# Factorisation-machine kernel: sum-of-squares term moved from TensorE to per-row norms on VectorE, with prepared gather indices, double-buffered weights and a delayed final add

A Trainium2 kernel in raw Bass, reviewed for correctness before it was run.

## The reference

~~~python
import numpy as np
import jax
import jax.numpy as jnp
def _softmax(x, axis=-1):
    return jax.nn.softmax(x, axis=axis)
def _gelu(x):
    return jax.nn.gelu(x, approximate=True)
def _silu(x):
    return jax.nn.silu(x)
def _sigmoid(x):
    return jax.nn.sigmoid(x)
def _layernorm(x, axis=-1, eps=1e-05):
    m = jnp.mean(x, axis=axis, keepdims=True)
    v = jnp.var(x, axis=axis, keepdims=True)
    return (x - m) / jnp.sqrt(v + eps)
def _scatter_add(tgt, idx, src, axis=0):
    return tgt.at[idx].add(src)
def _segment_sum(src, seg, n):
    return jax.ops.segment_sum(src, seg, n)
kernel_name = 'mk_rec_standalone_d1_rec_r8_ffe0c0'
def setup_inputs(seed: int=0):
    np.random.seed(seed)
    _w = jnp.asarray
    def _rec_inputs():
        import jax
        import jax.numpy as jnp
        _rk = jax.random.key(seed)
        r_xv = -9.80646e-05 + 1.00041 * jax.random.normal(jax.random.fold_in(_rk, 1), (2048, 32), jnp.float32)
        r_xi = jnp.stack([jax.random.randint(jax.random.fold_in(jax.random.fold_in(_rk, 2), 0), (2048,), 0, 1250, jnp.int32), jax.random.randint(jax.random.fold_in(jax.random.fold_in(_rk, 2), 1), (2048,), 0, 1250, jnp.int32), jax.random.randint(jax.random.fold_in(jax.random.fold_in(_rk, 2), 2), (2048,), 0, 1250, jnp.int32), jax.random.randint(jax.random.fold_in(jax.random.fold_in(_rk, 2), 3), (2048,), 3, 1250, jnp.int32), jax.random.randint(jax.random.fold_in(jax.random.fold_in(_rk, 2), 4), (2048,), 0, 1250, jnp.int32), jax.random.randint(jax.random.fold_in(jax.random.fold_in(_rk, 2), 5), (2048,), 0, 1250, jnp.int32), jax.random.randint(jax.random.fold_in(jax.random.fold_in(_rk, 2), 6), (2048,), 0, 1250, jnp.int32), jax.random.randint(jax.random.fold_in(jax.random.fold_in(_rk, 2), 7), (2048,), 0, 1250, jnp.int32), jax.random.randint(jax.random.fold_in(jax.random.fold_in(_rk, 2), 8), (2048,), 0, 1250, jnp.int32), jax.random.randint(jax.random.fold_in(jax.random.fold_in(_rk, 2), 9), (2048,), 0, 1250, jnp.int32), jax.random.randint(jax.random.fold_in(jax.random.fold_in(_rk, 2), 10), (2048,), 1, 1250, jnp.int32), jax.random.randint(jax.random.fold_in(jax.random.fold_in(_rk, 2), 11), (2048,), 1, 1250, jnp.int32), jax.random.randint(jax.random.fold_in(jax.random.fold_in(_rk, 2), 12), (2048,), 0, 9999, jnp.int32), jax.random.randint(jax.random.fold_in(jax.random.fold_in(_rk, 2), 13), (2048,), 0, 1250, jnp.int32), jax.random.randint(jax.random.fold_in(jax.random.fold_in(_rk, 2), 14), (2048,), 0, 1250, jnp.int32), jax.random.randint(jax.random.fold_in(jax.random.fold_in(_rk, 2), 15), (2048,), 2, 1250, jnp.int32), jax.random.randint(jax.random.fold_in(jax.random.fold_in(_rk, 2), 16), (2048,), 0, 1250, jnp.int32), jax.random.randint(jax.random.fold_in(jax.random.fold_in(_rk, 2), 17), (2048,), 0, 1250, jnp.int32), jax.random.randint(jax.random.fold_in(jax.random.fold_in(_rk, 2), 18), (2048,), 0, 1250, jnp.int32), jax.random.randint(jax.random.fold_in(jax.random.fold_in(_rk, 2), 19), (2048,), 0, 1250, jnp.int32), jax.random.randint(jax.random.fold_in(jax.random.fold_in(_rk, 2), 20), (2048,), 0, 1250, jnp.int32), jax.random.randint(jax.random.fold_in(jax.random.fold_in(_rk, 2), 21), (2048,), 0, 1250, jnp.int32), jax.random.randint(jax.random.fold_in(jax.random.fold_in(_rk, 2), 22), (2048,), 0, 1250, jnp.int32), jax.random.randint(jax.random.fold_in(jax.random.fold_in(_rk, 2), 23), (2048,), 0, 1250, jnp.int32), jax.random.randint(jax.random.fold_in(jax.random.fold_in(_rk, 2), 24), (2048,), 0, 1250, jnp.int32), jax.random.randint(jax.random.fold_in(jax.random.fold_in(_rk, 2), 25), (2048,), 1, 1250, jnp.int32), jax.random.randint(jax.random.fold_in(jax.random.fold_in(_rk, 2), 26), (2048,), 1, 1250, jnp.int32), jax.random.randint(jax.random.fold_in(jax.random.fold_in(_rk, 2), 27), (2048,), 2, 9999, jnp.int32), jax.random.randint(jax.random.fold_in(jax.random.fold_in(_rk, 2), 28), (2048,), 0, 1250, jnp.int32), jax.random.randint(jax.random.fold_in(jax.random.fold_in(_rk, 2), 29), (2048,), 0, 1250, jnp.int32), jax.random.randint(jax.random.fold_in(jax.random.fold_in(_rk, 2), 30), (2048,), 1, 1250, jnp.int32), jax.random.randint(jax.random.fold_in(jax.random.fold_in(_rk, 2), 31), (2048,), 0, 1250, jnp.int32)], axis=1)
        return (r_xv, r_xi)
    r_xv, r_xi = _rec_inputs()
    def _L0_rec_setup():
        import jax, jax.numpy as jnp
        import numpy as np
        F = 32
        V = 1250
        D = 496
        H = 1024
        OUT = 1
        B = 2048
        key = jax.random.key(seed)
        ks = jax.random.split(key, 8)
        xv = jax.random.normal(ks[0], (B, F), dtype=jnp.float32)
        xi = jax.random.randint(ks[1], (B, F), 0, V, dtype=jnp.int64)
        emb = jax.random.normal(ks[2], (F, V, D), dtype=jnp.float32) * 0.05
        W1 = jax.random.normal(ks[3], (F, H), dtype=jnp.float32) * (1.0 / np.sqrt(F))
        b1 = jax.random.normal(ks[4], (H,), dtype=jnp.float32) * 0.01
        W2 = jax.random.normal(ks[5], (H + D, OUT), dtype=jnp.float32) * (1.0 / np.sqrt(H + D))
        b2 = jax.random.normal(ks[6], (OUT,), dtype=jnp.float32) * 0.01
        return {'xv': xv, 'xi': xi, 'emb': emb, 'W1': W1, 'b1': b1, 'W2': W2, 'b2': b2}
    _L0_rec_all = _L0_rec_setup()
    _L0_rec_in = {k: v for k, v in _L0_rec_all.items() if k in ('emb', 'W1', 'b1', 'W2', 'b2')}
    del _L0_rec_all
    return {'r_xv': r_xv, 'r_xi': r_xi, 'L0_rec_emb': _L0_rec_in['emb'], 'L0_rec_W1': _L0_rec_in['W1'], 'L0_rec_b1': _L0_rec_in['b1'], 'L0_rec_W2': _L0_rec_in['W2'], 'L0_rec_b2': _L0_rec_in['b2']}
def reference(r_xv, r_xi, L0_rec_emb, L0_rec_W1, L0_rec_b1, L0_rec_W2, L0_rec_b2):
    import jax
    import jax.numpy as jnp
    def _L0_rec_ref(xv, xi, emb, W1, b1, W2, b2):
        import jax, jax.numpy as jnp
        import numpy as np
        F = 32
        V = 1250
        D = 496
        H = 1024
        OUT = 1
        B = 2048
        gathered = jax.vmap(lambda table, idx: table[idx], in_axes=(0, 1), out_axes=1)(emb, xi)
        e = gathered * xv[:, :, None]
        s = jnp.sum(e, axis=1)
        qi = 0.5 * (s * s - jnp.sum(e * e, axis=1))
        h = jax.nn.relu(xv @ W1 + b1)
        x = jnp.concatenate([qi, h], axis=1)
        return x @ W2 + b2
    y = _L0_rec_ref(r_xv, r_xi, L0_rec_emb, L0_rec_W1, L0_rec_b1, L0_rec_W2, L0_rec_b2)
    return y
_drawn_inputs = setup_inputs
def setup_inputs(seed=0):
    import zlib
    import numpy as np
    out = dict(_drawn_inputs(seed))
    spreads = {}
    factors = {'L0_rec_b1': 6.749}
    for name, (base, spread) in spreads.items():
        noise = np.random.default_rng([zlib.crc32(name.encode()), seed]).standard_normal(out[name].shape)
        drawn = base * np.exp(spread * noise) if base else spread * noise
        out[name] = jnp.asarray(drawn.astype(out[name].dtype))
    for name, factor in factors.items():
        out[name] = (out[name] * factor).astype(out[name].dtype)
    return out
~~~

## The kernel before

This version passed the check below.

~~~python
from contextlib import ExitStack
import concourse.bass as bass
from concourse import mybir
ALU = mybir.AluOpType
ACT = mybir.ActivationFunctionType
F32 = mybir.dt.float32
I32 = mybir.dt.int32
P = 128
GROUPS = 4
COLS = P // GROUPS
def fm_kernel(nc, index, value, value_t, emb, w1, b1, w2, b2, out):
    fields, batch = value_t.shape
    rows, dim = emb.shape
    vocab = rows // fields
    hidden = w1.shape[1]
    per = P // fields
    blocks = batch // P
    quads = P // (GROUPS * per)
    gathers = index.shape[1]
    in_block = quads * GROUPS
    halves = hidden // 512
    squares_ring = 4
    pair_arrived = 16 * GROUPS // 2
    assert per * quads == COLS and gathers == blocks * in_block and dim <= 512
    with ExitStack() as ctx:
        def sb(name, shape, dt=F32):
            return ctx.enter_context(nc.sbuf_tensor(name, shape, dt))
        def psum(name, shape):
            return ctx.enter_context(nc.psum_tensor(name, shape, F32))
        def sem(name):
            return ctx.enter_context(nc.semaphore(name))
        index_raw = sb("index_raw", [P, gathers], I32)
        index_wrap = sb("index_wrap", [P, gathers + in_block])
        values = sb("values", [P, 2, gathers + in_block])
        first_row = sb("first_row", [P, 1])
        last_row = sb("last_row", [P, 1])
        own_row = sb("own_row", [P, per])
        index_now = sb("index_now", [P, quads, GROUPS], I32)
        weights = sb("weights", [P, 2, quads, GROUPS, COLS])
        gathered = sb("gathered", [P, quads, GROUPS, dim])
        squares = sb("squares", [P, squares_ring, GROUPS, dim])
        weighted = sb("weighted", [P, 2 + halves, 512])
        w2_all = sb("w2_all", [P, dim + hidden])
        w1_b1 = sb("w1_b1", [fields + 1, hidden])
        value_rows = sb("value_rows", [fields + 1, batch])
        value_now = sb("value_now", [fields + 1, P])
        parts = sb("parts", [P, 3 + halves])
        y = sb("y", [P, blocks])
        sum_ps = psum("sum_ps", [P, 512])
        squares_ps = psum("squares_ps", [P, 512])
        sum_squared = psum("sum_squared", [P, 512])
        hidden_ps = psum("hidden_ps", [P, halves, 512])
        first_loaded = sem("first_loaded")
        index_loaded = sem("index_loaded")
        values_loaded = sem("values_loaded")
        w1_loaded = sem("w1_loaded")
        w2_loaded = sem("w2_loaded")
        rows_known = sem("rows_known")
        setup = sem("setup")
        index_ready = sem("index_ready")
        weights_ready = sem("weights_ready")
        fetched = [[sem(f"fetched{s}_{half}") for half in range(2)] for s in range(quads)]
        quad_issued = sem("quad_issued")
        squared = sem("squared")
        summed = sem("summed")
        quad_done = sem("quad_done")
        sum_squared_ready = sem("sum_squared_ready")
        sum_squared_used = sem("sum_squared_used")
        squares_used = sem("squares_used")
        value_now_ready = sem("value_now_ready")
        hidden_ready = sem("hidden_ready")
        hidden_used = sem("hidden_used")
        y_ready = sem("y_ready")
        stored = sem("stored")
        block = ctx.enter_context(nc.Block())
        @block.sync
        def _(sp):
            sp.dma_start(index_raw[:, 0:in_block], index[:, 0:in_block]).then_inc(first_loaded, 16)
            sp.dma_start(values[:, 0, 0:gathers], value).then_inc(values_loaded, 16)
            sp.dma_start(index_raw[:, in_block:gathers], index[:, in_block:]
                         ).then_inc(index_loaded, 16)
            sp.dma_start(w2_all[:], w2.rearrange("n o -> o n").to_broadcast([P, dim + hidden])
                         ).then_inc(w2_loaded, 16)
            sp.dma_start(parts[:, 2 + halves:], b2.to_broadcast([P, 1])).then_inc(w2_loaded, 16)
            by_block = out.rearrange("(c p) o -> p (c o)", p=P)
            with sp.Fori(0, blocks) as i:
                sp.wait_ge(y_ready, i + 2)
                sp.dma_start(by_block[:, bass.ds(i, 1)], y[:, bass.ds(i, 1)]).then_inc(stored, 16)
            sp.wait_ge(stored, 16 * blocks)
        @block.gpsimd
        def _(pool):
            for b in range(per):
                nc.gpsimd.iota(first_row[b * fields:(b + 1) * fields, :], [[0, 1]], base=0,
                               channel_multiplier=vocab,
                               allow_small_or_imprecise_dtypes=True).then_inc(rows_known, 1)
            with pool.Fori(0, blocks) as i:
                for s in range(quads):
                    pool.wait_ge(index_ready, i * quads + (s + 1))
                    pool.sem_inc(quad_issued, 1)
                    for j in range(GROUPS):
                        nc.gpsimd.indirect_dma_start(
                            out=gathered[:, s, j, :], out_offset=None, in_=emb,
                            in_offset=bass.IndirectOffsetOnAxis(ap=index_now[:, s, j:j + 1], axis=0),
                        ).then_inc(fetched[s][j // 2], 16)
        @block.scalar
        def _(act):
            act.dma_start(w1_b1[0:fields, :], w1).then_inc(w1_loaded, 16)
            act.dma_start(w1_b1[fields:fields + 1, :], b1).then_inc(w1_loaded, 16)
            act.dma_start(value_rows[0:fields, :], value_t).then_inc(w1_loaded, 16)
            with act.Fori(0, blocks) as i:
                for s in range(quads):
                    act.wait_ge(quad_done, i * quads + (s + 1))
                    for half in range(2):
                        pair = slice(2 * half, 2 * half + 2)
                        act.wait_ge(fetched[s][half], i * pair_arrived + pair_arrived)
                        nc.scalar.activation(squares[:, s % squares_ring, pair],
                                             gathered[:, s, pair], ACT.Square).then_inc(squared, 1)
                act.wait_ge(summed, i + 1)
                act.wait_ge(sum_squared_used, i + 1)
                nc.scalar.activation(sum_squared[:, 0:dim], sum_ps[:, 0:dim],
                                     ACT.Square).then_inc(sum_squared_ready, 1)
        @block.tensor
        def _(pe):
            def sum_fields(s, which, source, bank):
                for j in range(GROUPS):
                    last = nc.tensor.matmul(bank[j * COLS:(j + 1) * COLS, 0:dim],
                                            weights[:, which, s, j, :], source[:, j, :],
                                            start=(s == 0), stop=(s == quads - 1),
                                            tile_position=(0, j * COLS))
                return last
            def sum_squares(i, s):
                pe.wait_ge(squared, i * (2 * quads) + 2 * (s + 1))
                if s == 0:
                    pe.wait_ge(squares_used, i + 1)
                last = sum_fields(s, 1, squares[:, s % squares_ring], squares_ps)
                last.then_inc(quad_done, 1)
            pe.wait_ge(w1_loaded, 48)
            with pe.Fori(0, blocks) as i:
                for s in range(quads):
                    pe.wait_ge(weights_ready, i * quads + (s + 1))
                    for half in range(2):
                        pe.wait_ge(fetched[s][half], i * pair_arrived + pair_arrived)
                    if s == 0:
                        pe.wait_ge(sum_squared_ready, i + 1)
                    last = sum_fields(s, 0, gathered[:, s], sum_ps)
                    if s == quads - 1:
                        last.then_inc(summed, 1)
                    sum_squares(i, s)
                    if s == quads // 2:
                        pe.wait_ge(value_now_ready, i + 1)
                        pe.wait_ge(hidden_used, i * halves + halves)
                        for h in range(halves):
                            last = nc.tensor.matmul(hidden_ps[:, h, :], value_now[:],
                                                    w1_b1[:, h * 512:(h + 1) * 512],
                                                    start=True, stop=True)
                        last.then_inc(hidden_ready, 1)
        @block.vector
        def _(dve):
            def at(i, s):
                return bass.ds(i * in_block + s * GROUPS, GROUPS)
            def refill_index(i, s):
                nc.vector.tensor_scalar(index_now[:, s, :], index_wrap[:, at(i, s)], first_row[:],
                                        last_row[:], ALU.max, ALU.min).then_inc(index_ready, 1)
            def refill_weights(i, s):
                nc.vector.tensor_tensor(
                    weights[:, :, s, :, s * per:(s + 1) * per],
                    values[:, :, at(i, s)].unsqueeze(3).to_broadcast([P, 2, GROUPS, per]),
                    own_row[:].unsqueeze(1).unsqueeze(1).to_broadcast([P, 2, GROUPS, per]),
                    ALU.mult).then_inc(weights_ready, 1)
            done = [0]
            def step(instruction):
                done[0] += 1
                instruction.then_inc(setup, 1)
                dve.wait_ge(setup, done[0])
            def wrap(columns):
                step(nc.vector.tensor_scalar(index_wrap[:, columns], index_raw[:, columns], 0.0,
                                             float(vocab), ALU.is_lt, ALU.mult))
                step(nc.vector.scalar_tensor_tensor(
                    index_wrap[:, columns], index_wrap[:, columns], first_row[:],
                    index_raw[:, columns], ALU.add, ALU.add))
            dve.wait_ge(rows_known, per)
            step(nc.vector.tensor_scalar(last_row[:], first_row[:], float(vocab - 1), None, ALU.add))
            dve.wait_ge(first_loaded, 16)
            wrap(slice(0, in_block))
            for s in range(quads):
                refill_index(0, s)
            nc.vector.memset(weights[:], 0.0)
            nc.vector.memset(index_wrap[:, gathers:], 0.0)
            nc.vector.memset(values[:, :, gathers:], 0.0)
            step(nc.vector.memset(own_row[:], 0.0))
            dve.sem_inc(quad_done, squares_ring)
            dve.sem_inc(sum_squared_ready, 1)
            dve.sem_inc(sum_squared_used, 1)
            dve.sem_inc(squares_used, 1)
            dve.sem_inc(hidden_used, halves)
            dve.sem_inc(y_ready, 1)
            for b in range(per):
                nc.vector.memset(own_row[b * fields:(b + 1) * fields, b:b + 1], 1.0)
            dve.wait_ge(values_loaded, 16)
            step(nc.vector.tensor_tensor(values[:, 1, 0:gathers], values[:, 0, 0:gathers],
                                         values[:, 0, 0:gathers], ALU.mult))
            for s in range(quads):
                refill_weights(0, s)
            dve.wait_ge(index_loaded, 16)
            wrap(slice(in_block, gathers))
            step(nc.vector.memset(value_rows[fields:fields + 1, :], 1.0))
            dve.wait_ge(w1_loaded, 48)
            dve.wait_ge(w2_loaded, 32)
            with dve.Fori(0, blocks) as i:
                for s in range(quads):
                    dve.wait_ge(quad_done, i * quads + (squares_ring + s + 1))
                    if s == quads - 1:
                        nc.vector.scalar_tensor_tensor(
                            weighted[:, 1, 0:dim], squares_ps[:, 0:dim], -0.5, w2_all[:, 0:dim],
                            ALU.mult, ALU.mult, accum_out=parts[:, 1:2]).then_inc(squares_used, 1)
                        dve.wait_ge(hidden_used, i * halves + 2 * halves)
                        dve.wait_ge(sum_squared_used, i + 2)
                        dve.wait_ge(squares_used, i + 2)
                        nc.vector.tensor_reduce(y[:, bass.ds(i, 1)], parts[:],
                                                mybir.AxisListType.X, ALU.add).then_inc(y_ready, 1)
                    refill_index(i + 1, s)
                    refill_weights(i + 1, s)
                    if s == 0:
                        nc.vector.tensor_copy(value_now[:], value_rows[:, bass.ds(i * P, P)]
                                              ).then_inc(value_now_ready, 1)
                    if s == quads // 2 + 1:
                        dve.wait_ge(hidden_ready, i + 1)
                        dve.wait_ge(hidden_used, i * halves + halves)
                        dve.wait_ge(y_ready, i + 1)
                        for h in range(halves):
                            nc.vector.scalar_tensor_tensor(
                                weighted[:, 2 + h, :], hidden_ps[:, h, :], 0.0,
                                w2_all[:, dim + h * 512:dim + (h + 1) * 512], ALU.max, ALU.mult,
                                accum_out=parts[:, 2 + h:3 + h]).then_inc(hidden_used, 1)
                    if s == quads - 2:
                        dve.wait_ge(sum_squared_ready, i + 2)
                        nc.vector.scalar_tensor_tensor(
                            weighted[:, 0, 0:dim], sum_squared[:, 0:dim], 0.5, w2_all[:, 0:dim],
                            ALU.mult, ALU.mult, accum_out=parts[:, 0:1]
                        ).then_inc(sum_squared_used, 1)
def kernel(r_xv, r_xi, L0_rec_emb, L0_rec_W1, L0_rec_b1, L0_rec_W2, L0_rec_b2):
    import numpy as np
    import concourse.bacc as bacc
    from concourse.bass_utils import run_bass_kernel_spmd
    batch, fields = r_xv.shape
    per = P // fields
    quads = COLS // per
    def by_gather(a):
        a = np.asarray(a).reshape(batch // P, GROUPS, quads, per, fields)
        return np.ascontiguousarray(a.transpose(3, 4, 0, 2, 1).reshape(P, -1))
    emb = np.asarray(L0_rec_emb)
    arrays = {
        "index": by_gather(r_xi),
        "value": by_gather(r_xv),
        "value_t": np.ascontiguousarray(np.asarray(r_xv).T),
        "emb": emb.reshape(-1, emb.shape[2]),
        "w1": np.asarray(L0_rec_W1),
        "b1": np.asarray(L0_rec_b1).reshape(1, -1),
        "w2": np.asarray(L0_rec_W2),
        "b2": np.asarray(L0_rec_b2).reshape(1, 1),
    }
    nc = bacc.Bacc("TRN2", target_bir_lowering=False, num_devices=1)
    args = [nc.dram_tensor(n, a.shape, mybir.dt.from_np(a.dtype), kind="ExternalInput").ap()
            for n, a in arrays.items()]
    out = nc.dram_tensor("out", (batch, 1), F32, kind="ExternalOutput").ap()
    fm_kernel(nc, *args, out)
    return run_bass_kernel_spmd(nc, [arrays], core_ids=[0]).results[0]["out"]
~~~

## The change

The change takes the second set of selection matmuls off TensorE. ScalarE squares the gathered rows into PSUM. VectorE reduces each squared row against the output weights to one norm per gathered row, and one small matmul with a ones vector sums the scaled norms over fields. All gather indices are computed once up front, so GpSimd can refill a slot as soon as ScalarE and TensorE have read it. Weights are double-buffered by block parity, and the final add for a block is done during the next block.

~~~diff
--- before.py
+++ after.py
@@ -18,10 +18,10 @@
     quads = P // (GROUPS * per)
     gathers = index.shape[1]
     in_block = quads * GROUPS
     halves = hidden // 512
-    squares_ring = 4
-    pair_arrived = 16 * GROUPS // 2
+    pairs = 2
+    pair_arrived = 16 * GROUPS // pairs
     assert per * quads == COLS and gathers == blocks * in_block and dim <= 512
     with ExitStack() as ctx:
         def sb(name, shape, dt=F32):
             return ctx.enter_context(nc.sbuf_tensor(name, shape, dt))
@@ -29,28 +29,33 @@
             return ctx.enter_context(nc.psum_tensor(name, shape, F32))
         def sem(name):
             return ctx.enter_context(nc.semaphore(name))
         index_raw = sb("index_raw", [P, gathers], I32)
-        index_wrap = sb("index_wrap", [P, gathers + in_block])
+        index_wrap = sb("index_wrap", [P, gathers])
+        index_rows = sb("index_rows", [P, gathers], I32)
         values = sb("values", [P, 2, gathers + in_block])
         first_row = sb("first_row", [P, 1])
         last_row = sb("last_row", [P, 1])
         own_row = sb("own_row", [P, per])
-        index_now = sb("index_now", [P, quads, GROUPS], I32)
+        ones = sb("ones", [P, 1])
         weights = sb("weights", [P, 2, quads, GROUPS, COLS])
         gathered = sb("gathered", [P, quads, GROUPS, dim])
-        squares = sb("squares", [P, squares_ring, GROUPS, dim])
-        weighted = sb("weighted", [P, 2 + halves, 512])
+        weighted = sb("weighted", [P, 512])
         w2_all = sb("w2_all", [P, dim + hidden])
         w1_b1 = sb("w1_b1", [fields + 1, hidden])
         value_rows = sb("value_rows", [fields + 1, batch])
         value_now = sb("value_now", [fields + 1, P])
-        parts = sb("parts", [P, 3 + halves])
-        y = sb("y", [P, blocks])
+        sum_squared = sb("sum_squared", [P, 512])
+        norms = sb("norms", [P, quads, GROUPS])
+        norms_scaled = sb("norms_scaled", [P, quads, GROUPS])
+        norms_spread = sb("norms_spread", [P, GROUPS, quads, per])
+        parts = sb("parts", [P, 2 + halves])
+        partial = sb("partial", [P, 1])
+        y = sb("y", [P, blocks + 1])
+        squares = psum("squares", [P, GROUPS, 512])
         sum_ps = psum("sum_ps", [P, 512])
-        squares_ps = psum("squares_ps", [P, 512])
-        sum_squared = psum("sum_squared", [P, 512])
         hidden_ps = psum("hidden_ps", [P, halves, 512])
+        norm_ps = psum("norm_ps", [P, 512])
         first_loaded = sem("first_loaded")
         index_loaded = sem("index_loaded")
         values_loaded = sem("values_loaded")
         w1_loaded = sem("w1_loaded")
@@ -58,19 +63,21 @@
         rows_known = sem("rows_known")
         setup = sem("setup")
         index_ready = sem("index_ready")
         weights_ready = sem("weights_ready")
-        fetched = [[sem(f"fetched{s}_{half}") for half in range(2)] for s in range(quads)]
-        quad_issued = sem("quad_issued")
+        fetched = [[sem(f"fetched{s}_{half}") for half in range(pairs)] for s in range(quads)]
         squared = sem("squared")
+        normed = sem("normed")
         summed = sem("summed")
-        quad_done = sem("quad_done")
         sum_squared_ready = sem("sum_squared_ready")
         sum_squared_used = sem("sum_squared_used")
-        squares_used = sem("squares_used")
         value_now_ready = sem("value_now_ready")
         hidden_ready = sem("hidden_ready")
         hidden_used = sem("hidden_used")
+        scaled = sem("scaled")
+        spread_ready = sem("spread_ready")
+        norm_ready = sem("norm_ready")
+        partial_ready = sem("partial_ready")
         y_ready = sem("y_ready")
         stored = sem("stored")
         block = ctx.enter_context(nc.Block())
         @block.sync
@@ -80,165 +87,184 @@
             sp.dma_start(index_raw[:, in_block:gathers], index[:, in_block:]
                          ).then_inc(index_loaded, 16)
             sp.dma_start(w2_all[:], w2.rearrange("n o -> o n").to_broadcast([P, dim + hidden])
                          ).then_inc(w2_loaded, 16)
-            sp.dma_start(parts[:, 2 + halves:], b2.to_broadcast([P, 1])).then_inc(w2_loaded, 16)
+            sp.dma_start(parts[:, 1 + halves:], b2.to_broadcast([P, 1])).then_inc(w2_loaded, 16)
             by_block = out.rearrange("(c p) o -> p (c o)", p=P)
             with sp.Fori(0, blocks) as i:
                 sp.wait_ge(y_ready, i + 2)
-                sp.dma_start(by_block[:, bass.ds(i, 1)], y[:, bass.ds(i, 1)]).then_inc(stored, 16)
+                sp.dma_start(by_block[:, bass.ds(i, 1)], y[:, bass.ds(i + 1, 1)]).then_inc(stored, 16)
             sp.wait_ge(stored, 16 * blocks)
         @block.gpsimd
         def _(pool):
             for b in range(per):
                 nc.gpsimd.iota(first_row[b * fields:(b + 1) * fields, :], [[0, 1]], base=0,
                                channel_multiplier=vocab,
                                allow_small_or_imprecise_dtypes=True).then_inc(rows_known, 1)
-            with pool.Fori(0, blocks) as i:
+            for i in range(blocks):
+                if i < 2:
+                    pool.wait_ge(index_ready, i + 1)
                 for s in range(quads):
-                    pool.wait_ge(index_ready, i * quads + (s + 1))
-                    pool.sem_inc(quad_issued, 1)
+                    if i > 0:
+                        pool.wait_ge(squared, ((i - 1) * quads + s + 1) * pairs)
+                        pool.wait_ge(summed, (i - 1) * quads + s + 1)
                     for j in range(GROUPS):
+                        g = i * in_block + s * GROUPS + j
                         nc.gpsimd.indirect_dma_start(
                             out=gathered[:, s, j, :], out_offset=None, in_=emb,
-                            in_offset=bass.IndirectOffsetOnAxis(ap=index_now[:, s, j:j + 1], axis=0),
-                        ).then_inc(fetched[s][j // 2], 16)
+                            in_offset=bass.IndirectOffsetOnAxis(ap=index_rows[:, g:g + 1], axis=0),
+                        ).then_inc(fetched[s][j // pairs], 16)
         @block.scalar
         def _(act):
             act.dma_start(w1_b1[0:fields, :], w1).then_inc(w1_loaded, 16)
             act.dma_start(w1_b1[fields:fields + 1, :], b1).then_inc(w1_loaded, 16)
             act.dma_start(value_rows[0:fields, :], value_t).then_inc(w1_loaded, 16)
             with act.Fori(0, blocks) as i:
                 for s in range(quads):
-                    act.wait_ge(quad_done, i * quads + (s + 1))
-                    for half in range(2):
-                        pair = slice(2 * half, 2 * half + 2)
+                    for half in range(pairs):
+                        pair = slice(pairs * half, pairs * half + pairs)
                         act.wait_ge(fetched[s][half], i * pair_arrived + pair_arrived)
-                        nc.scalar.activation(squares[:, s % squares_ring, pair],
+                        act.wait_ge(normed, i * in_block + (s * GROUPS + pairs * (half + 1)))
+                        nc.scalar.activation(squares[:, pair, 0:dim],
                                              gathered[:, s, pair], ACT.Square).then_inc(squared, 1)
-                act.wait_ge(summed, i + 1)
+                act.wait_ge(summed, i * quads + quads)
                 act.wait_ge(sum_squared_used, i + 1)
                 nc.scalar.activation(sum_squared[:, 0:dim], sum_ps[:, 0:dim],
                                      ACT.Square).then_inc(sum_squared_ready, 1)
         @block.tensor
         def _(pe):
-            def sum_fields(s, which, source, bank):
-                for j in range(GROUPS):
-                    last = nc.tensor.matmul(bank[j * COLS:(j + 1) * COLS, 0:dim],
-                                            weights[:, which, s, j, :], source[:, j, :],
-                                            start=(s == 0), stop=(s == quads - 1),
-                                            tile_position=(0, j * COLS))
-                return last
-            def sum_squares(i, s):
-                pe.wait_ge(squared, i * (2 * quads) + 2 * (s + 1))
-                if s == 0:
-                    pe.wait_ge(squares_used, i + 1)
-                last = sum_fields(s, 1, squares[:, s % squares_ring], squares_ps)
-                last.then_inc(quad_done, 1)
+            def sum_norms(k):
+                pe.wait_ge(spread_ready, k)
+                pe.wait_ge(partial_ready, k)
+                nc.tensor.matmul(norm_ps[:, 0:1], norms_spread[:], ones[:], start=True, stop=True
+                                 ).then_inc(norm_ready, 1)
             pe.wait_ge(w1_loaded, 48)
-            with pe.Fori(0, blocks) as i:
-                for s in range(quads):
-                    pe.wait_ge(weights_ready, i * quads + (s + 1))
-                    for half in range(2):
-                        pe.wait_ge(fetched[s][half], i * pair_arrived + pair_arrived)
-                    if s == 0:
-                        pe.wait_ge(sum_squared_ready, i + 1)
-                    last = sum_fields(s, 0, gathered[:, s], sum_ps)
-                    if s == quads - 1:
+            with pe.Fori(0, blocks // 2) as pair_of_blocks:
+                for parity in range(2):
+                    i = pair_of_blocks * 2 + parity
+                    pe.wait_ge(weights_ready, i + 1)
+                    pe.wait_ge(sum_squared_ready, i + 1)
+                    for s in range(quads):
+                        for half in range(pairs):
+                            pe.wait_ge(fetched[s][half], i * pair_arrived + pair_arrived)
+                        for j in range(GROUPS):
+                            last = nc.tensor.matmul(sum_ps[j * COLS:(j + 1) * COLS, 0:dim],
+                                                    weights[:, parity, s, j, :], gathered[:, s, j, :],
+                                                    start=(s == 0), stop=(s == quads - 1),
+                                                    tile_position=(0, j * COLS))
                         last.then_inc(summed, 1)
-                    sum_squares(i, s)
-                    if s == quads // 2:
-                        pe.wait_ge(value_now_ready, i + 1)
-                        pe.wait_ge(hidden_used, i * halves + halves)
-                        for h in range(halves):
-                            last = nc.tensor.matmul(hidden_ps[:, h, :], value_now[:],
-                                                    w1_b1[:, h * 512:(h + 1) * 512],
-                                                    start=True, stop=True)
-                        last.then_inc(hidden_ready, 1)
+                        if s == 0:
+                            sum_norms(i + 1)
+                        if s == 2:
+                            pe.wait_ge(value_now_ready, i + 1)
+                            pe.wait_ge(hidden_used, i * halves + halves)
+                            for h in range(halves):
+                                last = nc.tensor.matmul(hidden_ps[:, h, :], value_now[:],
+                                                        w1_b1[:, h * 512:(h + 1) * 512],
+                                                        start=True, stop=True)
+                            last.then_inc(hidden_ready, 1)
+            sum_norms(blocks + 1)
         @block.vector
         def _(dve):
-            def at(i, s):
-                return bass.ds(i * in_block + s * GROUPS, GROUPS)
-            def refill_index(i, s):
-                nc.vector.tensor_scalar(index_now[:, s, :], index_wrap[:, at(i, s)], first_row[:],
-                                        last_row[:], ALU.max, ALU.min).then_inc(index_ready, 1)
-            def refill_weights(i, s):
-                nc.vector.tensor_tensor(
-                    weights[:, :, s, :, s * per:(s + 1) * per],
-                    values[:, :, at(i, s)].unsqueeze(3).to_broadcast([P, 2, GROUPS, per]),
-                    own_row[:].unsqueeze(1).unsqueeze(1).to_broadcast([P, 2, GROUPS, per]),
-                    ALU.mult).then_inc(weights_ready, 1)
             done = [0]
             def step(instruction):
                 done[0] += 1
                 instruction.then_inc(setup, 1)
                 dve.wait_ge(setup, done[0])
-            def wrap(columns):
+            def rows_of(columns):
                 step(nc.vector.tensor_scalar(index_wrap[:, columns], index_raw[:, columns], 0.0,
                                              float(vocab), ALU.is_lt, ALU.mult))
                 step(nc.vector.scalar_tensor_tensor(
                     index_wrap[:, columns], index_wrap[:, columns], first_row[:],
                     index_raw[:, columns], ALU.add, ALU.add))
+                nc.vector.tensor_scalar(index_rows[:, columns], index_wrap[:, columns], first_row[:],
+                                        last_row[:], ALU.max, ALU.min).then_inc(index_ready, 1)
+            def refill_weights(i, parity):
+                for s in range(quads):
+                    last = nc.vector.tensor_tensor(
+                        weights[:, parity, s, :, s * per:(s + 1) * per],
+                        values[:, 0, bass.ds(i * in_block + s * GROUPS, GROUPS)
+                               ].unsqueeze(2).to_broadcast([P, GROUPS, per]),
+                        own_row[:].unsqueeze(1).to_broadcast([P, GROUPS, per]), ALU.mult)
+                last.then_inc(weights_ready, 1)
+            def finish(k):
+                dve.wait_ge(norm_ready, k + 1)
+                nc.vector.tensor_tensor(y[:, bass.ds(k, 1)], partial[:], norm_ps[:, 0:1], ALU.add
+                                        ).then_inc(y_ready, 1)
             dve.wait_ge(rows_known, per)
             step(nc.vector.tensor_scalar(last_row[:], first_row[:], float(vocab - 1), None, ALU.add))
             dve.wait_ge(first_loaded, 16)
-            wrap(slice(0, in_block))
-            for s in range(quads):
-                refill_index(0, s)
+            rows_of(slice(0, in_block))
             nc.vector.memset(weights[:], 0.0)
-            nc.vector.memset(index_wrap[:, gathers:], 0.0)
             nc.vector.memset(values[:, :, gathers:], 0.0)
+            nc.vector.memset(ones[:], 1.0)
+            nc.vector.memset(partial[:], 0.0)
+            nc.vector.memset(norms_spread[:], 0.0)
             step(nc.vector.memset(own_row[:], 0.0))
-            dve.sem_inc(quad_done, squares_ring)
+            dve.sem_inc(normed, GROUPS)
             dve.sem_inc(sum_squared_ready, 1)
             dve.sem_inc(sum_squared_used, 1)
-            dve.sem_inc(squares_used, 1)
             dve.sem_inc(hidden_used, halves)
-            dve.sem_inc(y_ready, 1)
+            dve.sem_inc(spread_ready, 1)
+            dve.sem_inc(partial_ready, 1)
             for b in range(per):
-                nc.vector.memset(own_row[b * fields:(b + 1) * fields, b:b + 1], 1.0)
+                last = nc.vector.memset(own_row[b * fields:(b + 1) * fields, b:b + 1], 1.0)
+            step(last)
             dve.wait_ge(values_loaded, 16)
+            refill_weights(0, 0)
             step(nc.vector.tensor_tensor(values[:, 1, 0:gathers], values[:, 0, 0:gathers],
                                          values[:, 0, 0:gathers], ALU.mult))
-            for s in range(quads):
-                refill_weights(0, s)
             dve.wait_ge(index_loaded, 16)
-            wrap(slice(in_block, gathers))
+            rows_of(slice(in_block, gathers))
+            dve.wait_ge(w1_loaded, 48)
             step(nc.vector.memset(value_rows[fields:fields + 1, :], 1.0))
-            dve.wait_ge(w1_loaded, 48)
             dve.wait_ge(w2_loaded, 32)
-            with dve.Fori(0, blocks) as i:
-                for s in range(quads):
-                    dve.wait_ge(quad_done, i * quads + (squares_ring + s + 1))
-                    if s == quads - 1:
-                        nc.vector.scalar_tensor_tensor(
-                            weighted[:, 1, 0:dim], squares_ps[:, 0:dim], -0.5, w2_all[:, 0:dim],
-                            ALU.mult, ALU.mult, accum_out=parts[:, 1:2]).then_inc(squares_used, 1)
-                        dve.wait_ge(hidden_used, i * halves + 2 * halves)
-                        dve.wait_ge(sum_squared_used, i + 2)
-                        dve.wait_ge(squares_used, i + 2)
-                        nc.vector.tensor_reduce(y[:, bass.ds(i, 1)], parts[:],
-                                                mybir.AxisListType.X, ALU.add).then_inc(y_ready, 1)
-                    refill_index(i + 1, s)
-                    refill_weights(i + 1, s)
-                    if s == 0:
-                        nc.vector.tensor_copy(value_now[:], value_rows[:, bass.ds(i * P, P)]
-                                              ).then_inc(value_now_ready, 1)
-                    if s == quads // 2 + 1:
-                        dve.wait_ge(hidden_ready, i + 1)
-                        dve.wait_ge(hidden_used, i * halves + halves)
-                        dve.wait_ge(y_ready, i + 1)
-                        for h in range(halves):
+            with dve.Fori(0, blocks // 2) as pair_of_blocks:
+                for parity in range(2):
+                    i = pair_of_blocks * 2 + parity
+                    nc.vector.tensor_copy(value_now[:], value_rows[:, bass.ds(i * P, P)]
+                                          ).then_inc(value_now_ready, 1)
+                    for s in range(quads):
+                        for j in range(GROUPS):
+                            if j % pairs == 0:
+                                dve.wait_ge(squared, i * (quads * pairs) + (s * pairs + j // pairs + 1))
                             nc.vector.scalar_tensor_tensor(
-                                weighted[:, 2 + h, :], hidden_ps[:, h, :], 0.0,
-                                w2_all[:, dim + h * 512:dim + (h + 1) * 512], ALU.max, ALU.mult,
-                                accum_out=parts[:, 2 + h:3 + h]).then_inc(hidden_used, 1)
-                    if s == quads - 2:
-                        dve.wait_ge(sum_squared_ready, i + 2)
-                        nc.vector.scalar_tensor_tensor(
-                            weighted[:, 0, 0:dim], sum_squared[:, 0:dim], 0.5, w2_all[:, 0:dim],
-                            ALU.mult, ALU.mult, accum_out=parts[:, 0:1]
-                        ).then_inc(sum_squared_used, 1)
+                                weighted[:, 0:dim], squares[:, j, 0:dim], -0.5, w2_all[:, 0:dim],
+                                ALU.mult, ALU.mult, accum_out=norms[:, s, j:j + 1]).then_inc(normed, 1)
+                        if s == 1:
+                            finish(i)
+                        if s == 3:
+                            dve.wait_ge(summed, i * quads + 1)
+                            refill_weights(i + 1, 1 - parity)
+                        if s == 4:
+                            dve.wait_ge(hidden_ready, i + 1)
+                            for h in range(halves):
+                                nc.vector.scalar_tensor_tensor(
+                                    weighted[:], hidden_ps[:, h, :], 0.0,
+                                    w2_all[:, dim + h * 512:dim + (h + 1) * 512], ALU.max, ALU.mult,
+                                    accum_out=parts[:, 1 + h:2 + h]).then_inc(hidden_used, 1)
+                    dve.wait_ge(normed, i * in_block + (in_block + GROUPS))
+                    nc.vector.tensor_tensor(
+                        norms_scaled[:].rearrange("p s j -> p (s j)"),
+                        norms[:].rearrange("p s j -> p (s j)"),
+                        values[:, 1, bass.ds(i * in_block, in_block)], ALU.mult).then_inc(scaled, 1)
+                    dve.wait_ge(scaled, i + 1)
+                    nc.vector.tensor_tensor(
+                        norms_spread[:],
+                        norms_scaled[:].rearrange("p s j -> p j s").unsqueeze(3).to_broadcast(
+                            [P, GROUPS, quads, per]),
+                        own_row[:].unsqueeze(1).unsqueeze(1).to_broadcast([P, GROUPS, quads, per]),
+                        ALU.mult).then_inc(spread_ready, 1)
+                    dve.wait_ge(sum_squared_ready, i + 2)
+                    nc.vector.scalar_tensor_tensor(
+                        weighted[:, 0:dim], sum_squared[:, 0:dim], 0.5, w2_all[:, 0:dim],
+                        ALU.mult, ALU.mult, accum_out=parts[:, 0:1]).then_inc(sum_squared_used, 1)
+                    dve.wait_ge(sum_squared_used, i + 2)
+                    dve.wait_ge(hidden_used, i * halves + 2 * halves)
+                    nc.vector.tensor_reduce(partial[:], parts[:], mybir.AxisListType.X, ALU.add
+                                            ).then_inc(partial_ready, 1)
+            dve.wait_ge(partial_ready, blocks + 1)
+            finish(blocks)
 def kernel(r_xv, r_xi, L0_rec_emb, L0_rec_W1, L0_rec_b1, L0_rec_W2, L0_rec_b2):
     import numpy as np
     import concourse.bacc as bacc
     from concourse.bass_utils import run_bass_kernel_spmd
~~~

## The check

The check is the build for the chip, then a run in the instruction-level simulator with its race detector on. The run must end, and the outputs must be finite and agree with the reference within bounds. The ways it can end:

A. it passes
B. a data race: two accesses to the same memory (SBUF, PSUM or DRAM) that nothing orders, a PSUM bank conflict among them
C. a semaphore race: a wait that different increments can meet, or an increment or clear that is not ordered with a wait and can change what the wait sees
D. deadlock or hang: instructions wait on each other for ever, whether the build finds the cycle, the simulator stops, or the run times out
E. NaN or inf turns up in an output or on the way
F. wrong values: finite, but they differ from the reference by more than the check allows
G. a read of memory that was never written or still holds another tile's data, or an access out of bounds
H. the build refuses the kernel: no space, an operand or instruction that the hardware rules do not allow, or a check of the builder such as low-precision accumulation
I. the chip stops the program with an error

## The review, before the run

Sizes: `per` 4, `quads` 8, `blocks` 16, `in_block` 32, `gathers` 512, `halves` 2, `pair_arrived` 32.

**Space.** PSUM is `squares` 4 + `sum_ps` 1 + `hidden_ps` 2 + `norm_ps` 1 = 8 banks, exactly full. SBUF is about 105 KB per partition. Both fit.

**Gathers.** A slot is refilled only after `squared >= ((i-1)*quads+s+1)*pairs` and `summed >= (i-1)*quads+s+1`. Both readers are therefore done and have passed their `fetched` waits. Two DMAs of 16 give 32 per trip, matching `i * pair_arrived + pair_arrived`. `index_ready` reaches 1 and then 2, and GpSimd waits for both. Safe.

**`squares` banks.** `normed` starts at 4. For s=1, half 0, ScalarE waits for 6, so VectorE has finished j=0 and j=1 of s=0. VectorE waits for `squared` per pair. ScalarE and VectorE are always on different bank pairs. Safe.

**`sum_ps`, `sum_squared`, `hidden_ps`.** These are closed by `summed`, `sum_squared_ready`, `sum_squared_used`, `hidden_ready` and `hidden_used`, with initial credits 1, 1 and 2 on `sum_squared_ready`, `sum_squared_used` and `hidden_used`.

**Weights parity.** `refill_weights(i + 1, 1 - parity)` follows `summed >= i*quads+1`, so block i-1 has left that half. `weights_ready` is 1 before the loop and i+2 after block i. The last refill reads columns 512 to 543, which are zeroed.

**Norm path.**
- `finish(i)` waits for `norm_ready >= i+1`, so TensorE has read `norms_spread` before VectorE rewrites it.
- TensorE's wait on `partial_ready` also orders the write of `partial` before its read in `finish`.
- `norm_ps` is rewritten only after a `spread_ready` that follows `finish`.
- `norms` and `norms_scaled` have self-waits on `normed` and `scaled`.
- `parts` is covered by `sum_squared_used` and `hidden_used` before the reduce, and by the next `finish` before it is rewritten.

**Output.** `y` has 17 columns and column 0 is a dummy of zeros. `finish(16)` brings `y_ready` to 17, which is SP's last wait. `spread_ready` and `partial_ready` also end at 17. No wait cycle was found.

**Layout and numerics.** `norms_spread` column j*32+s*4+b equals the output partition of `sum_ps`. The value columns are s*4+j, as in `norms`. The sum is fp32 throughout. No unwritten read was found. The stationary operand `norms_spread[:]` has three free dimensions, and one ScalarE write spans two banks. Both look legal, with a small build risk.

**Least trusted: `weighted`.** Before, it was `[P, 2 + halves, 512]`, with one slot per reduction and waits between reuses. Now it is `[P, 512]`, and every reduction writes the same bytes.

Within one quad, `if j % pairs == 0` places a wait only before j=0 and j=2. Ops j=0 and j=1 write `weighted[:, 0:dim]` back to back with nothing between them. The wait before j=2 is on ScalarE's second square, which needed only older norms. For s=1 that square waits for `normed >= 8`, which is the initial 4 plus the four ops of s=0. It says nothing about j=1 of s=1.

The two `hidden_ps` reductions on `weighted[:]` also have no wait between them. The `sum_squared` reduction is preceded by a wait on `normed`, which does order it.

The values in `weighted` are never read, so results cannot go wrong through it. The ordering is still only VectorE program order. The Trainium skill's VectorE page reports that the drain between two such ops does not make a same-engine read-after-write safe without a semaphore. It does not measure write-after-write. Elsewhere this kernel has a wait where VectorE touches its own bytes again: a self-wait, as in `step(...)`, `normed` and `scaled`, or a wait on TensorE, as in `finish`.

The unsynchronised `sum_ps` accumulation on TensorE passed before, so some same-engine overwrites are accepted. That may be specific to matmuls. If the detector wants a semaphore between two VectorE writes, the first pair, j=0 and j=1 of block 0, is reported.

Chances: A 37, B 52, C 2, D 2, E 1, F 2, G 1, H 3, I 0.

Forecast: B

## The result

The version failed with a data race.

~~~text
RaceCondition: Single-core race (core 0)
WRITE(weighted) without proper synchronization with prior op WRITE(weighted) which is DVE instruction #29, but this WRITE is only synchronized with DVE instructions through #27.
Prior Instruction I-2184 : DVE TensorScalarPtr wait:S[squared]>=R[DVE_tmp_2181] out=[dt.float32@weighted_set:[[512, 128], [1, 496]], dt.float32@norms_set:[[32, 128], [1, 1]]] in=[dt.float32@squares_set:[[2048, 128], [1, 496]], -0.5, dt.float32@w2_all_set:[[1520, 128], [1, 496]]] op0=AluOpType.mult reverse0=False op1=AluOpType.mult reverse1=False apply_transpose=False is_tensor_scalar_addr=False is_scalar_tensor_tensor=True is_tensor_tensor_scan=False negate_second_output=False  update:S[normed]++1
Current Instruction I-2185 : DVE TensorScalarPtr out=[dt.float32@weighted_set:[[512, 128], [1, 496]], dt.float32@norms_set+1:[[32, 128], [1, 1]]] in=[dt.float32@squares_set+512:[[2048, 128], [1, 496]], -0.5, dt.float32@w2_all_set:[[1520, 128], [1, 496]]] op0=AluOpType.mult reverse0=False op1=AluOpType.mult reverse1=False apply_transpose=False is_tensor_scalar_addr=False is_scalar_tensor_tensor=True is_tensor_tensor_scan=False negate_second_output=False  update:S[normed]++1
~~~

## The repair

A later version passed the same check. Against the failing version:

~~~diff
--- before.py
+++ after.py
@@ -39,7 +39,7 @@
         ones = sb("ones", [P, 1])
         weights = sb("weights", [P, 2, quads, GROUPS, COLS])
         gathered = sb("gathered", [P, quads, GROUPS, dim])
-        weighted = sb("weighted", [P, 512])
+        weighted = sb("weighted", [P, GROUPS + halves + 1, 512])
         w2_all = sb("w2_all", [P, dim + hidden])
         w1_b1 = sb("w1_b1", [fields + 1, hidden])
         value_rows = sb("value_rows", [fields + 1, batch])
@@ -228,7 +228,7 @@
                             if j % pairs == 0:
                                 dve.wait_ge(squared, i * (quads * pairs) + (s * pairs + j // pairs + 1))
                             nc.vector.scalar_tensor_tensor(
-                                weighted[:, 0:dim], squares[:, j, 0:dim], -0.5, w2_all[:, 0:dim],
+                                weighted[:, j, 0:dim], squares[:, j, 0:dim], -0.5, w2_all[:, 0:dim],
                                 ALU.mult, ALU.mult, accum_out=norms[:, s, j:j + 1]).then_inc(normed, 1)
                         if s == 1:
                             finish(i)
@@ -239,7 +239,7 @@
                             dve.wait_ge(hidden_ready, i + 1)
                             for h in range(halves):
                                 nc.vector.scalar_tensor_tensor(
-                                    weighted[:], hidden_ps[:, h, :], 0.0,
+                                    weighted[:, GROUPS + h, :], hidden_ps[:, h, :], 0.0,
                                     w2_all[:, dim + h * 512:dim + (h + 1) * 512], ALU.max, ALU.mult,
                                     accum_out=parts[:, 1 + h:2 + h]).then_inc(hidden_used, 1)
                     dve.wait_ge(normed, i * in_block + (in_block + GROUPS))
@@ -256,7 +256,7 @@
                         ALU.mult).then_inc(spread_ready, 1)
                     dve.wait_ge(sum_squared_ready, i + 2)
                     nc.vector.scalar_tensor_tensor(
-                        weighted[:, 0:dim], sum_squared[:, 0:dim], 0.5, w2_all[:, 0:dim],
+                        weighted[:, GROUPS + halves, 0:dim], sum_squared[:, 0:dim], 0.5, w2_all[:, 0:dim],
                         ALU.mult, ALU.mult, accum_out=parts[:, 0:1]).then_inc(sum_squared_used, 1)
                     dve.wait_ge(sum_squared_used, i + 2)
                     dve.wait_ge(hidden_used, i * halves + 2 * halves)
~~~

## Which parts matter

Each of these was run through the same check:

- only the part of the repair at lines 42 to 42 (from `weighted = sb("weighted", [P, 512])`) of the failing version: was refused by the build ("IndexError: slice (Some(0), Some(496), None) for dimension 1 is out of range [0, 7] for [128, 7, 512] /   line 292, in kernel: fm_kernel(nc, *args, out) /   line 166, in fm_kernel: @block.vector")
- only the part of the repair at lines 231 to 231 (from `weighted[:, 0:dim], squares[:, j, 0:dim], -0.5, w2_all[:, 0:dim],`) of the failing version: was refused by the build ("IndexError: too many indices for AP: access pattern is 2-dimensional, but 3 were indexed /   line 292, in kernel: fm_kernel(nc, *args, out) /   line 166, in fm_kernel: @block.vector")
- only the part of the repair at lines 242 to 242 (from `weighted[:], hidden_ps[:, h, :], 0.0,`) of the failing version: was refused by the build ("IndexError: too many indices for AP: access pattern is 2-dimensional, but 3 were indexed /   line 292, in kernel: fm_kernel(nc, *args, out) /   line 166, in fm_kernel: @block.vector")
- only the part of the repair at lines 259 to 259 (from `weighted[:, 0:dim], sum_squared[:, 0:dim], 0.5, w2_all[:, 0:dim],`) of the failing version: was refused by the build ("IndexError: too many indices for AP: access pattern is 2-dimensional, but 3 were indexed /   line 292, in kernel: fm_kernel(nc, *args, out) /   line 166, in fm_kernel: @block.vector")
- the repair without its part at lines 42 to 42 (from `weighted = sb("weighted", [P, 512])`) of the failing version: was refused by the build ("IndexError: too many indices for AP: access pattern is 2-dimensional, but 3 were indexed /   line 292, in kernel: fm_kernel(nc, *args, out) /   line 166, in fm_kernel: @block.vector")
- the repair without its part at lines 231 to 231 (from `weighted[:, 0:dim], squares[:, j, 0:dim], -0.5, w2_all[:, 0:dim],`) of the failing version: was refused by the build ("IndexError: slice (Some(0), Some(496), None) for dimension 1 is out of range [0, 7] for [128, 7, 512] /   line 292, in kernel: fm_kernel(nc, *args, out) /   line 166, in fm_kernel: @block.vector")

## Why

**The fault.** The change shrinks the scratch output to `weighted = sb("weighted", [P, 512])`. Every VectorE reduction with an `accum_out` still writes its elementwise product somewhere, and now all of them write overlapping bytes. The row reductions write `weighted[:, 0:dim]`, the hidden reductions write `weighted[:]`, and the `sum_squared` reduction writes `weighted[:, 0:dim]` again.

**The pair in the message.** The prior instruction writes `norms_set` at offset 0 and reads `squares_set` at offset 0, which is s=0, j=0. The current one writes `norms_set+1` and reads `squares_set+512`, which is s=0, j=1. The first carries `wait:S[squared]`. The second carries no wait, because `if j % pairs == 0` is false at j=1.

**The numbers.** Count VectorE instructions from one, leaving out waits and `sem_inc`:

- `last_row` is 1, and the first `rows_of` is 2 to 4.
- The six memsets are 5 to 10, and the four `own_row` memsets are 11 to 14.
- `refill_weights(0, 0)` is 15 to 22, and the squared values are 23.
- The second `rows_of` is 24 to 26, and the `value_rows` memset is 27.
- `tensor_copy` into `value_now` is 28, j=0 is 29 and j=1 is 30.

Number 27 is the last `step(...)`, the last VectorE self-wait before the loop. So "synchronized with DVE instructions through #27" fits exactly, and the pair lies in block 0. The `squared` wait at j=0 adds nothing. The ScalarE square behind it asks for `normed >= 2`, which the initial `sem_inc(normed, GROUPS)` already satisfies.

**Other pairs of the same kind, by reading.** These are not run.

- The wait before j=2 implies only that the previous quad's four reductions are done.
- The wait before the next quad's j=0 implies only j=0 and j=1 of this quad, not j=2 and j=3.
- h=0 is not ordered after j=3 of s=4, and h=1 is not ordered after h=0.

**The repair.** `weighted` becomes `[P, GROUPS + halves + 1, 512]`, seven slots. Row j writes slot j, hidden half h writes slot `GROUPS + h`, and the `sum_squared` product takes the last slot. No semaphore is added; the overlap between unordered writes is gone.

Each slot's next use was already ordered. ScalarE's wait `i * in_block + (s * GROUPS + pairs * (half + 1))`, less the credit of 4, requires the same pair of the previous quad to be done. VectorE then waits on the resulting `squared`. The hidden slots are covered by the block-end wait on `hidden_used`, and the last slot by the wait on `sum_squared_used`. This removes the cause rather than silencing the check.

**What the part runs show.** Every partial version listed was refused by the build, because the tile's rank and its slices must change together. They show that the lines are coupled. They do not show which reuse the detector would report.

By reading, the separate last slot is not needed for ordering. The `normed` wait stands before that write, and the `sum_squared_used` wait stands after it. Giving it slot 0 instead is not run. Slots for the four rows and the two halves do matter by the orderings above.

## On a chip

No harm to the result is visible in this kernel: nothing reads `weighted`, and each reduction's accumulator output goes to its own column of `norms` or `parts`, so either order of the two writes leaves the output unchanged. That rests on the code; the Trainium skill's VectorE page measures stale same-engine reads after writes without a semaphore, and nothing shown measures two writes.

## The review in hindsight

The review was right and named the exact pair. The deciding step was reading the loop for waits: "ops j=0 and j=1 write `weighted[:, 0:dim]` back to back with nothing between them". It then checked whether the wait before j=2 reached back far enough, working out that `normed >= 8` is the initial 4 plus the four ops of s=0. It also compared the new shape with the old one, which had a slot per reduction.

Its list was not complete. It did not mention that the next quad's j=0 is unordered after j=2 and j=3, nor that h=0 is unordered after j=3 of s=4. Neither gap affected the forecast.

It left open whether the detector wants a semaphore between two VectorE writes, and the run answers that it does. Unsynchronised accumulation into one PSUM bank on TensorE, which the earlier passing version also had, is not evidence about VectorE writes to SBUF.

## What to carry to other kernels

When a scratch tile is shrunk or shared, list every instruction that writes or reads it, including products kept only because an accumulator output is wanted, and find the wait between each neighbouring pair. Program order on VectorE did not satisfy the race detector for two writes to the same bytes, even though nothing reads them. Work each wait out to the instruction it proves complete: a wait on another engine's progress may reach back only to an earlier trip. Enough slots, each reused only after a wait that covers its last write, cured it here without any new semaphore.
